# A change to a kernel

A Trainium2 kernel in raw Bass. Each change is traced through the code before it is run; then its result is given, and at the end why.

## The inputs

The reference program's inputs, by name, type and shape:

~~~text
L0_attn_x: float32 [1, 1024, 256]
L0_attn_Wq: float32 [256, 256]
L0_attn_Wk: float32 [64, 256]
L0_attn_Wv: float32 [64, 256]
L0_attn_Wo: float32 [256, 256]
L0_ffn_w_gate: float32 [256, 8]
L0_ffn_w1: float32 [8, 256, 512]
L0_ffn_w3: float32 [8, 256, 512]
L0_ffn_w2: float32 [8, 512, 256]
L1_attn_in_proj_w: float32 [10272, 256]
L1_attn_conv_w: float32 [6144, 1, 4]
L1_attn_conv_b: float32 [6144]
L1_attn_dt_bias: float32 [32]
L1_attn_A_log: float32 [32]
L1_attn_D: float32 [32]
L1_attn_norm_w: float32 [4096]
L1_attn_out_proj_w: float32 [256, 4096]
L1_ffn_w_gate: float32 [256, 1024]
L1_ffn_w_up: float32 [256, 1024]
L1_ffn_w_down: float32 [1024, 256]
~~~

## The kernel

This version passes the check below. Parts that the changes do not touch are left out, as marked.

~~~python
from contextlib import ExitStack
import concourse.bass as bass
from concourse import mybir
F32 = mybir.dt.float32
F32R = mybir.dt.float32r
BF16 = mybir.dt.bfloat16
U32 = mybir.dt.uint32
I32 = mybir.dt.int32
ALU = mybir.AluOpType
ACT = mybir.ActivationFunctionType
AX_X = mybir.AxisListType.X
P = 128
D = 256
S = 1024
TT = S // P
KD = D // P
BANK = 512
LN_EPS = 1e-5
class Space:
    def __init__(self, nc, ctx, prefix):
        self.nc, self.ctx, self.prefix, self.sems = nc, ctx, prefix, []
    def sb(self, name, shape, dt=F32):
        return self.ctx.enter_context(self.nc.sbuf_tensor(f"{self.prefix}_{name}", shape, dt))
    def ps(self, name, shape, dt=F32):
        return self.ctx.enter_context(self.nc.psum_tensor(f"{self.prefix}_{name}", shape, dt))
    def sem(self, name):
        self.sems.append(self.ctx.enter_context(self.nc.semaphore(f"{self.prefix}_{name}")))
        return self.sems[-1]
# ... lines 29 to 47 left out
        last = nc.vector.bn_stats(stats[:, t, :], x[:, t, :])
    return last
class LayerNorm:
    def __init__(self, sp, stats, banks, keep_f32=True, parts=None):
        self.banks = banks
        self.stats = stats
# ... lines 54 to 56 left out
        self.eps = sp.sb("ln_eps", [P, 1])
# ... lines 58 to 68 left out
    PAIRS = TT // 2
# ... lines 70 to 76 left out
        for half in range(2):
# ... lines 78 to 92 left out
        for half in range(2):
# ... lines 94 to 118 left out
EXPERTS = 8
# ... lines 120 to 128 left out
def moe_layer(nc, xres, stats, ident, route, w_gate, w1, w3, w2, rows, sums, pool_dma, tag):
    with ExitStack() as ctx:
        sp = Space(nc, ctx, tag)
# ... lines 132 to 134 left out
        eps = sp.sb("eps", [P, 1])
# ... lines 136 to 151 left out
        more = sp.sb("more_than", [P, EXPERTS, EXPERTS])
        count = sp.sb("items_of", [P, EXPERTS])
        upto = sp.sb("items_up_to", [P, EXPERTS])
        before = sp.sb("items_before", [P, EXPERTS])
# ... lines 156 to 179 left out
        out_ps = [sp.ps(f"out{b}", [P, BANK]) for b in range(2)]
# ... lines 181 to 234 left out
        def _(dve):
            step = 0
            def then(ins):
                nonlocal step
                step += 1
                ins.then_inc(q["router"], 1)
                dve.wait_ge(q["router"], step)
# ... lines 242 to 329 left out
            def weigh(i):
                b = i % 2
                dve.wait_ge(q["out_done"], i + 1)
                if i == 0:
                    dve.wait_ge(q["slot_w_done"], 1)
                if i >= 2:
                    dve.wait_ge(summed, 16 * (i - 1))
                nc.vector.tensor_scalar(y[b][:], out_ps[b][:, 0:D], slot_w[:, i:i + 1], None, ALU.mult).then_inc(q["y_done"], 1)
# ... lines 338 to 498 left out
def attention_layer(nc, xres, stats, ident, cos_t, sin_t, w_qkv, w_o, tag):
    with ExitStack() as ctx:
        sp = Space(nc, ctx, tag)
# ... lines 502 to 529 left out
        turn_ps = sp.ps("turn", [P, 4, P])
# ... lines 531 to 534 left out
        wh, wl = sp.sem("w_hi_done"), sp.sem("w_lo_done")
# ... lines 536 to 546 left out
        fin = sp.sem("added")
# ... lines 548 to 953 left out
def sparse_ffn_layer(nc, xres, stats, ident, w_gate, w_up, w_down, tag, is_last=False):
    with ExitStack() as ctx:
        sp = Space(nc, ctx, tag)
# ... lines 957 to 959 left out
        eps = sp.sb("eps", [P, 1])
# ... lines 961 to 984 left out
        out_ps = sp.ps("out", [P, D])
        w_parts = (("gate", 0), ("up", 0), ("gate", 1), ("up", 1), ("down", 0))
        loaded = {(n, c): sp.sem(f"{n}{c}_loaded") for n, c in w_parts}
        w_hi_done = sp.sem("w_hi_done")
        w_lo_done = {n: sp.sem(f"w_{n}_lo_done") for n in w_names}
        eps_done, mv_done, std_done, rstd_done = (sp.sem(n) for n in ("eps_done", "mv_done", "std_done", "rstd_done"))
        xn_done, x_turned, x_hi_done, x_lo_done = (sp.sem(n) for n in ("xn_done", "x_turned", "x_hi_done", "x_lo_done"))
        gate_done, up_done, silu_done, h_done = (sp.sem(n) for n in ("gate_done", "up_done", "silu_done", "h_done"))
        mag_done, sparse, steps = sp.sem("mag_done"), sp.sem("sparse"), sp.sem("sparsify_steps")
        h_turned, hT_hi_done, hT_lo_done = (sp.sem(n) for n in ("h_turned", "hT_hi_done", "hT_lo_done"))
        out_done, added = sp.sem("out_done"), sp.sem("added")
# ... lines 996 to 1024 left out
        def _(dve):
# ... lines 1026 to 1071 left out
            def add(t):
# ... lines 1073 to 1106 left out
            else:
# ... lines 1108 to 1110 left out
                dve.wait_ge(added, TT)
                token_stats(nc, stats, xres, (TT - 1,))
        @block.scalar
        def _(act):
            def split(n, c):
                act.wait_ge(loaded[n, c], 16)
                nc.scalar.copy(w_hi[n][:, :, part(n, c)], w_raw[n][:, :, part(n, c)]).then_inc(w_hi_done, 1)
            act.wait_ge(mv_done, TT)
            act.wait_ge(eps_done, 1)
            nc.scalar.activation(std[:], mv[:, :, 1], ACT.Sqrt, bias=eps[:]).then_inc(std_done, 1)
            split("gate", 0)
            split("up", 0)
            def x_high(t, b):
                act.wait_ge(x_turned, t + 1)
                nc.scalar.copy(xT_hi[b][:], xT_ps[:]).then_inc(x_hi_done, 1)
            def turned_high(t):
                for c in range(2):
# ... lines 1128 to 1130 left out
                    nc.scalar.copy(hT_hi[:, 4 * c:4 * c + 4, :], hT_ps[c][:]).then_inc(hT_hi_done, 1)
# ... lines 1132 to 1134 left out
            def body(t, b):
                first, last = static(t) and t == 0, static(t) and t == TT - 1
                for c in range(2):
                    act.wait_ge(gate_done, 2 * t + c + 1)
# ... lines 1139 to 1154 left out
        def _(pe):
            def turn_x(t, b):
# ... lines 1157 to 1161 left out
                last.then_inc(x_turned, 1)
            def ups(t, b, c, between=lambda: None):
# ... lines 1164 to 1167 left out
                for n, bank, done in (("gate", gate_ps[c], gate_done), ("up", up_ps[c], up_done)):
                    if static(t) and t == 0:
                        pe.wait_ge(w_lo_done[n], c + 1)
# ... lines 1171 to 1186 left out
            def down(t):
                pe.wait_ge(hT_lo_done, 2 * t + 2)
                if static(t) and t == 0:
                    pe.wait_ge(w_lo_done["down"], 1)
                else:
                    pe.wait_ge(added, t)
# ... lines 1193 to 1208 left out
HM = 32
PD = 128
NS_ = 128
G = 8
IN = HM * PD
# ... lines 1214 to 1216 left out
NORM_HEADS = IN // G // PD
NC = S // P
NORM_EPS = 1e-6
MASKED = -1e30
def conv_scalar(nc, out, ps, w, bias):
    return nc.scalar.activation(out, ps, ACT.Identity, bias=bias, scale=w(TAPS - 1))
# ... lines 1223 to 1225 left out
def mamba_layer(nc, xres, stats, ident, triangle, mask, in_w, conv_w, conv_b, dt_bias, a_log, d_skip, norm_w, out_w, tag):
    with ExitStack() as ctx:
        sp = Space(nc, ctx, tag)
        keep = dict(
            xhi=sp.sb("xnT_hi", [P, KD, S], F32R), xlo=sp.sb("xnT_lo", [P, KD, S], F32R),
            cT=sp.sb("cT", [P, G, S]),
            b_tok=sp.sb("b_tok", [P, G, NC - 1, NS_]),
# ... lines 1233 to 1248 stand in the diff
        dt, ncum, w_conv, b_conv = keep["dt"], keep["ncum"], keep["w_conv"], keep["b_conv"]
        wdt = sp.sb("w_dt", [P, KD, HM])
        wdt_hi = sp.sb("w_dt_hi", [P, KD, HM], F32R)
        wdt_lo = sp.sb("w_dt_lo", [P, KD, HM], F32R)
        bias = sp.sb("dt_bias", [P, HM])
        alog = sp.sb("a_log", [P, HM])
        a = sp.sb("a", [P, HM])
        tri = sp.sb("triangle", [P, P])
        ones = sp.sb("ones", [P, P])
        z = sp.sb("z", [P, NC, HM])
# ... lines 1259 to 1265 stand in the diff
        pre = [sp.sb(f"conv{n}", [P, S]) for n in range(2)]
        bT = [sp.sb(f"bT{b}", [P, S]) for b in range(2)]
        proj_ps = [sp.ps(f"proj{n}", [P, S]) for n in range(2)]
        turn_ps = [sp.ps(f"turn{n}", [P, 4, P]) for n in range(2)]
        cb_ps = [sp.ps(f"cb{n}", [P, 4, P]) for n in range(2)]
        ln = LayerNorm(sp, stats, [turn_ps_flat(t) for t in turn_ps + cb_ps], keep_f32=False, parts=(keep["xhi"], keep["xlo"]))
        small_in, wdt_in, wdt_split = sp.sem("small_in"), sp.sem("w_dt_in"), sp.sem("w_dt_split")
        w_in = [sp.sem(f"w_in{b}") for b in range(2)]
        w_hi_done, w_lo_done = sp.sem("w_hi_done"), sp.sem("w_lo_done")
# ... lines 1275 to 1280 stand in the diff
        ctx.callback(sp.clear_sems)
        block = ctx.enter_context(nc.Block())
        def edge(g):
            return (isinstance(g, int) and g == 0), (isinstance(g, int) and g == G - 1)
        def is_group(g, k):
# ... lines 1286 to 1294 left out
        def _(sync):
            sync.dma_start(wdt[:], in_w[:, DT0:DT0 + HM].rearrange("(k p) n -> p k n", p=P)).then_inc(wdt_in, 16)
# ... lines 1297 to 1299 left out
            for dst, src in small:
                sync.dma_start(dst, src).then_inc(small_in, 16)
# ... lines 1302 to 1304 left out
                    sync.dma_start(w_raw[b][:, :, n, :], src).then_inc(w_in[b], 16)
            load(0, 0)
            load(1, 1)
            load_head(sync, in_w, keep["w_raw"], 0, head_in)
            with sync.Fori(0, G // 2 - 1) as i:
# ... lines 1310 to 1319 stand in the diff
                pool.wait_ge(w_hi_done, g + 1)
                nc.gpsimd.tensor_tensor(w_lo[b][:], w_raw[b][:], f32(w_hi[b][:]), ALU.subtract).then_inc(w_lo_done, 1)
            with pool.Fori(0, G // 2) as i:
                for b in range(2):
                    low(2 * i + b, b)
            pool.wait_ge(head_split, 1)
            nc.gpsimd.tensor_tensor(keep["w_lo"][0][:], keep["w_raw"][:], f32(keep["w_hi"][0][:]),
                                    ALU.subtract).then_inc(head_split, 1)
        @block.vector
        def _(dve):
# ... lines 1330 to 1332 left out
            def then(ins):
                nonlocal n
                n += 1
                ins.then_inc(step, 1)
                dve.wait_ge(step, n)
            def step_sizes():
# ... lines 1339 to 1344 left out
                then(nc.vector.scalar_tensor_tensor(dt[:], z[:], 0.0, z2[:], ALU.max, ALU.add))
                then(nc.vector.scalar_tensor_tensor(adt[:], dt[:], -1.0, a[:].unsqueeze(1).broadcast_to(heads), ALU.mult, ALU.mult))
            def decays():
                dve.wait_ge(cum_mm, 1)
# ... lines 1349 to 1360 stand in the diff
                tile = HM + G * n + g
                for k in (2, 1, 0):
                    dve.wait_ge(first_tap, 2 * g + n + 1) if k == 2 else dve.wait_ge(tapped, 6 * g + 3 * n + 2 - k)
                    conv_tap(nc, pre[n][:], proj_ps[n][:], w(tile), k).then_inc(tapped, 1)
            def body(g, b):
                taps(g, 0)
                if is_group(g, 1):
                    decays()
                taps(g, 1)
# ... lines 1370 to 1376 stand in the diff
            nc.scalar.copy(wdt_hi[:], wdt[:]).then_inc(wdt_split, 1)
            def high(g, b):
                act.wait_ge(w_in[b], 32 * (g // 2 + 1) if isinstance(g, int) else 16 * (g - b) + 32)
                if not isinstance(g, int) or g >= 2:
                    act.wait_ge(projected, 2 * (g - 1))
                nc.scalar.copy(w_hi[b][:], w_raw[b][:]).then_inc(w_hi_done, 1)
            ln.scalar(nc, before_copies=lambda: high(0, 0))
            act.wait_ge(small_in, 7 * 16)
            def step_sizes():
                act.wait_ge(step, 2)
                nc.scalar.activation(z2[:], z2[:], ACT.Exp).then_inc(act_step, 1)
                act.wait_ge(consts, 1)
                act.wait_ge(act_step, 1)
                nc.scalar.activation(a[:], alog[:], ACT.Exp)
                nc.scalar.activation(z2[:], z2[:], ACT.Ln, bias=ones[:, 0:1]).then_inc(act_step, 1)
            def decays():
                act.wait_ge(step, 6)
                nc.scalar.activation(keep["to_end"][:], z2[:], ACT.Exp)
# ... lines 1395 to 1402 stand in the diff
                if not edge(g)[0]:
                    act.wait_ge(silu_done, 2 * g - 1 + n)
                conv_scalar(nc, pre[n][:].unsqueeze(1), proj_ps[n][:].unsqueeze(1), lambda k: w_conv[:, bass.ds(tile, 1), k],
                            b_conv[:, bass.ds(tile, 1)]).then_inc(first_tap, 1)
            def silu(g, b, n):
                act.wait_ge(tapped, 6 * g + 3 * n + 3)
# ... lines 1409 to 1414 left out
                nc.scalar.activation(out, pre[n][:].unsqueeze(1), ACT.Silu).then_inc(silu_done, 1)
            def copy_b(g):
                for half in range(2):
                    act.wait_ge(b_turned, 2 * g + half + 1)
                    c = 4 - half
                    nc.scalar.copy(b_tok[:, bass.ds(g, 1), 4 * half:4 * half + c, :],
                                   turn_ps[half][:, 0:c, :].unsqueeze(1)).then_inc(b_copied, 1)
            def copy_cb(g):
                for half in range(2):
                    act.wait_ge(cb_mm, 2 * g + half + 1)
                    nc.scalar.copy(cb[:, bass.ds(g, 1), 4 * half:4 * half + 4, :], cb_ps[half][:].unsqueeze(1)).then_inc(cb_copied, 1)
# ... lines 1426 to 1445 left out
            nc.scalar.copy(keep["w_hi"][0][:], keep["w_raw"][:]).then_inc(head_split, 1)
# ... lines 1447 to 1449 left out
        def _(pe):
            ln.tensor(nc, ident)
            def project(g, b, n):
                pe.wait_ge(w_lo_done, g + 1)
                pe.wait_ge(tapped, 6 * g - 3 + 3 * n) if not edge(g)[0] else None
# ... lines 1455 to 1462 left out
            def turn_b(g, b):
                pe.wait_ge(silu_done, 2 * g + 1)
                if is_group(g, 1):
                    pe.wait_ge(cumT_done, 2)
# ... lines 1467 to 1491 left out
            def running_sums():
                pe.wait_ge(consts, 1)
                pe.wait_ge(step, 4)
                flat = cb_ps[1][:].rearrange("p c n -> p (c n)")
                rhs = adt[:].rearrange("p c h -> p (c h)")
# ... lines 1497 to 1507 stand in the diff
                project(g, b, 0)
                if is_group(g, 1):
                    running_sums()
                if not first:
# ... lines 1512 to 1520 left out
            turn_b(G - 1, 1)
            products(G - 1, 1)
def load_head(sync, in_w, w_raw, n, loaded):
    for m, col in enumerate((X0, 0)):
        src = in_w[:, bass.ds(col + n * PD, PD)].rearrange("(k p) n -> p k n", p=P)
# ... lines 1526 to 1544 stand in the diff
        states = sp.sb("states", [P, NC - 1, PD])
        v = sp.sb("v", [P, NORM_HEADS + 2, S])
# ... lines 1547 to 1574 stand in the diff
        PAIRS = TT // 2
        OUT_PAIRS = ((0, None), (1, 2), (3, None), (None, None))
        SUMS = NORM_HEADS - 1
        def is_at(n, k):
            return isinstance(n, int) and n == k
        def after(n, k):
            return not isinstance(n, int) or n >= k
        def v_row(j):
            jn = j % NORM_HEADS
            return jn + 2 if jn >= 2 else 2 * (j // NORM_HEADS) + jn
        def heads(eng, body):
            for n in range(G):
                body(n, n, n // NORM_HEADS)
            with eng.Fori(1, HM // G - 1) as i:
                for j in range(G):
                    body(i * G + j, j, i * (G // NORM_HEADS) + j // NORM_HEADS)
            for n in range(HM - G, HM):
# ... lines 1592 to 1598 stand in the diff
                load_head(sync, in_w, w_raw, n, w_in[b])
            def load_out(gw):
                if after(gw, 1):
                    sync.wait_ge(q["out_mm"], PAIRS * gw)
                src = out_w[bass.ds(gw * NORM_HEADS * PD, NORM_HEADS * PD), :].rearrange("(j p) d -> p j d", p=P)
                sync.dma_start(w_out[:], src).then_inc(w_out_in, 16)
# ... lines 1605 to 1615 stand in the diff
        @block.gpsimd
# ... lines 1617 to 1635 stand in the diff
            def xend_of(n):
                if after(n, 1):
                    pool.wait_ge(q["state_mm"], n)
                for half in range(2):
                    cs = slice(4 * half, min(4 * half + 4, NC - 1))
                    pool.wait_ge(q["xdt_done"], 2 * n + half + 1)
                    nc.gpsimd.tensor_tensor(xend[:, cs, :], xdt[:, cs, :], to_end[:, cs, bass.ds(n, 1)]
                                            .broadcast_to([P, cs.stop - cs.start, PD]), ALU.mult).then_inc(q["xend_done"], 1)
            def sum_squares(n, j, gw):
                jn = j % NORM_HEADS
                if jn:
                    pool.wait_ge(q["squared"], n + 1)
                    pool.wait_ge(q["summed"], SUMS * gw + jn - 1)
                    nc.gpsimd.tensor_tensor(squares[:], squares[:], gs[j % 2][:], ALU.add).then_inc(q["summed"], 1)
            def scale_out(gw):
                pool.wait_ge(w_out_in, 16 * (gw + 1))
                nc.gpsimd.tensor_tensor(w_out[:], w_out[:], norm_w[:, bass.ds(gw * NORM_HEADS, NORM_HEADS)]
                                        .unsqueeze(2).broadcast_to([P, NORM_HEADS, D]), ALU.mult).then_inc(q["w_out_scaled"], 1)
# ... lines 1654 to 1670 stand in the diff
        def _(dve):
            def w(n):
                return lambda k: w_conv[:, bass.ds(n, 1), k]
            def tap(n, j, k):
                if k == 2:
                    dve.wait_ge(q["first_tap"], n + 1)
                else:
                    dve.wait_ge(q["tapped"], 3 * n + 2 - k)
                conv_tap(nc, xs[j % 2][:], proj_ps[:], w(n), k).then_inc(q["tapped"], 1)
            def scale_x(n):
                for half in range(2):
                    dve.wait_ge(q["x_turned"], 2 * n + half + 1)
                    if after(n, 1):
                        dve.wait_ge(q["state_mm"], n)
                        dve.wait_ge(q["xend_done"], 2 * n)
                    nc.vector.tensor_tensor(xdt[:, 4 * half:4 * half + 4, :], turn_ps[half][:],
                                            dt[:, 4 * half:4 * half + 4, bass.ds(n, 1)].broadcast_to([P, 4, PD]),
                                            ALU.mult).then_inc(q["xdt_done"], 1)
            def weigh(n, g, half):
                cs = slice(4 * half, 4 * half + 4)
                dve.wait_ge(q["decay_done"], 2 * n + half + 1)
                nc.vector.tensor_tensor(decay[:, cs, :], decay[:, cs, :], cb[:, g, cs, :], ALU.mult).then_inc(q["weighed"], 1)
            def scan_state(n, c):
                new = turn_ps[c // 4][:, c % 4, :]
                if c == 0:
                    dve.wait_ge(q["state_mm"], n + 1)
                    if after(n, 1):
                        dve.wait_ge(q["y_mm"], n)
                    nc.vector.tensor_copy(states[:, 0, :], new).then_inc(q["state_done"], 1)
                else:
                    dve.wait_ge(q["state_done"], (NC - 1) * n + c)
# ... lines 1702 to 1712 stand in the diff
                    dve.wait_ge(q["out_mm"], PAIRS * gw)
                nc.vector.tensor_tensor(v[:, v_row(j), :], xs[b][:], gs[b][:], ALU.mult).then_inc(q["v_done"], 1)
            def copy_sums(gw):
                dve.wait_ge(q["norm_mm"], gw + 1)
                if after(gw, 1):
                    dve.wait_ge(q["std_done"], gw)
                nc.vector.tensor_copy(sums[:], turn_ps[1][:, 3, 0:TT]).then_inc(q["sums_done"], 1)
            def norm(gw):
# ... lines 1721 to 1729 stand in the diff
                    last = nc.vector.scalar_tensor_tensor(xres[:, t, :], out[:, m, :], rnorm[:, t:t + 1],
                                                          xres[:, t, :], ALU.mult, ALU.add)
                last.then_inc(q["added"], 1)
            def body(n, j, gw):
# ... lines 1734 to 1756 stand in the diff
            for k in (2, 1, 0):
                tap(0, 0, k)
            scale_x(0)
            for half in range(2):
                weigh(0, 0, half)
# ... lines 1762 to 1764 left out
            for p in range(PAIRS):
                add_out(G - 1, p, tail_ps[p])
                dve.wait_ge(q["added"], PAIRS * (G - 1) + p + 1)
                token_stats(nc, stats, xres, (2 * p, 2 * p + 1))
        @block.scalar
        def _(act):
            def high(n, b):
                act.wait_ge(w_in[b], 32 * ((n + 1) // 2) if isinstance(n, int) else 16 * (n + b))
                if after(n, 2):
                    act.wait_ge(q["gate_projected"], n - 1)
                nc.scalar.copy(w_hi[b][:], w_raw[:]).then_inc(q["w_hi_done"], 1)
            def tap(n, j):
                act.wait_ge(q["x_projected"], n + 1)
                if after(n, 2):
                    act.wait_ge(q["v_done"], n - 1)
                conv_scalar(nc, xs[j % 2][:].unsqueeze(1), proj_ps[:].unsqueeze(1), lambda k: w_conv[:, bass.ds(n, 1), k],
                            b_conv[:, bass.ds(n, 1)]).then_inc(q["first_tap"], 1)
            def x_of(n, j):
                act.wait_ge(q["tapped"], 3 * n + 3)
                nc.scalar.activation(xs[j % 2][:], xs[j % 2][:], ACT.Silu).then_inc(q["x_done"], 1)
            def gate_of(n, j, gw):
                act.wait_ge(q["gate_projected"], n + 1)
                jn2 = (j - 2) % NORM_HEADS
                if after(n, 2):
                    if jn2 == 0:
                        act.wait_ge(q["v_done"], n - 1)
# ... lines 1791 to 1809 stand in the diff
                act.wait_ge(q["v_done"], n + 1)
                if jn == 0 and after(n, 1):
                    act.wait_ge(q["norm_mm"], gw)
                nc.scalar.activation((gs[j % 2] if jn else squares)[:], v[:, v_row(j), :], ACT.Square).then_inc(q["squared"], 1)
            def norm(gw):
                act.wait_ge(q["sums_done"], gw + 1)
                if after(gw, 1):
                    act.wait_ge(q["rnorm_done"], gw)
# ... lines 1818 to 1838 stand in the diff
        @block.tensor
        def _(pe):
            def project(n, j, m):
                b = j % 2
                if m == 0:
                    if after(n, 1):
                        pe.wait_ge(q["w_lo_done"], n)
                    if after(n, 1):
                        pe.wait_ge(q["gate_done"], n)
                else:
                    pe.wait_ge(q["tapped"], 3 * n + 3)
                for half in range(2):
                    cols = slice(half * BANK, (half + 1) * BANK)
                    for k in range(KD):
# ... lines 1853 to 1869 stand in the diff
                    pe.wait_ge(q["sums_done"], gw)
                if after(n, 1):
                    pe.wait_ge(q["state_done"], (NC - 1) * n)
                for half in range(2):
# ... lines 1874 to 1876 left out
                    last.then_inc(q["x_turned"], 1)
            def in_chunks(n):
                if after(n, 1):
                    pe.wait_ge(q["y_done"], n)
                for c in range(NC):
                    if c % 4 == 0:
                        pe.wait_ge(q["weighed"], 2 * n + c // 4 + 1)
                        pe.wait_ge(q["xdt_done"], 2 * n + c // 4 + 1)
                    last = nc.tensor.matmul(y_ps[:, c * P:(c + 1) * P], xdt[:, c, :], decay[:, c, :],
                                            start=(c % 4 == 0), stop=False, skip_group_check=True)
                last.then_inc(q["in_chunk"], 1)
            def new_states(n, g, sums_of):
                for c in range(NC - 1):
                    if c % 4 == 0:
                        pe.wait_ge(q["xend_done"], 2 * n + c // 4 + 1)
# ... lines 1892 to 1895 left out
                last.then_inc(q["state_mm"], 1)
            def from_states(n):
                pe.wait_ge(q["state_done"], (NC - 1) * (n + 1))
                pe.wait_ge(q["cgrow_done"], n + 1)
                for c in range(1, NC):
                    last = nc.tensor.matmul(y_ps[:, c * P:(c + 1) * P], states[:, c - 1, :], cgrow[:, (c - 1) * P:c * P],
                                            start=False, stop=True, skip_group_check=True)
                last.then_inc(q["y_mm"], 1)
            def norm_sums(gw):
                pe.wait_ge(q["summed"], SUMS * (gw + 1))
                for t in range(TT):
# ... lines 1907 to 1920 stand in the diff
                                            w_out[:, jn, :], start=(jn == 0), stop=(jn == NORM_HEADS - 1))
                if m == 1:
                    last.then_inc(q["out_mm"], 1)
            def body(n, j, gw):
                b = (j // NORM_HEADS + 1) % 2
                pairs = OUT_PAIRS[j % NORM_HEADS] if after(gw, 1) else (None, None)
# ... lines 1927 to 1954 stand in the diff
            for p in range(PAIRS):
                for m in range(2):
                    project_out(G - 1, (G - 1) % 2, p, m, tail_ps[p])
                if p == 0:
                    norm_sums(G - 1)
def routing_tables(nc, keep, xres, ident, stats, x, ident_in, triangle, places):
# ... lines 1961 to 1964 left out
    with ExitStack() as ctx:
        sp = Space(nc, ctx, "main")
# ... lines 1967 to 1977 left out
        def _(sync):
            sync.dma_start(xres[:], x.rearrange("b (t p) d -> p (b t) d", p=P)).then_inc(loaded, 16)
            sync.dma_start(ident[:], ident_in).then_inc(loaded, 16)
            sync.dma_start(eights[:], places.partition_broadcast(P)).then_inc(loaded, 16)
            sync.dma_start(upper_f[:], triangle).then_inc(upper_in, 16)
            sync.wait_ge(cleared, 1)
            for n in range(2):
                for scratch in route["dram"][n]:
                    sync.dma_start(scratch[S:ROWS, :], zeros[:]).then_inc(spare_rows, 16)
# ... lines 1987 to 1989 left out
        def _(pool):
            nc.gpsimd.memset(zeros[:], 0.0).then_inc(cleared, 1)
            nc.gpsimd.iota(counted[:], [[1, P]], base=0, channel_multiplier=0).then_inc(made, 1)
            nc.gpsimd.iota(tokens[:], [[0, CHOICES], [P, TT]], base=1, channel_multiplier=1).then_inc(made, 1)
            nc.gpsimd.iota(spares[:], [[0, 1]], base=S + 1, channel_multiplier=1).then_inc(made, 1)
# ... lines 1995 to 2008 left out
def macaron_kernel(nc, x, out, ident_in, triangle, mask, places, cos_t, sin_t, moe_gate, moe_w1, moe_w3, moe_w2,
                   w_qkv, w_o, ffn_gate, ffn_up, ffn_down, in_w, conv_w, conv_b, dt_bias, a_log, d_skip, norm_w, out_w):
    with ExitStack() as ctx:
        sp = Space(nc, ctx, "main")
        xres = sp.sb("residual", [P, TT, D])
        ident = sp.sb("ident", [P, P])
        stats = sp.sb("token_stats", [P, TT, 6])
# ... lines 2016 to 2028 left out
        with nc.Block() as block:
            @block.sync
            def _(sync):
                sync.dma_start(out.rearrange("b (t p) d -> p (b t) d", p=P), xres[:]).then_inc(stored, 16)
# ... lines 2033 to 2039 left out
    half = np.arange(ROT, dtype=np.float32)
# ... lines 2041 to 2071 left out
~~~

## The check

Each version is built for the chip and then run in the instruction-level simulator with its race detector on. The run must end, and the outputs must be finite and agree with the reference within bounds. A version can fail by a data race, a semaphore race, a deadlock, NaN or inf, wrong values, a read of memory that it has not written, or a refusal by the build. The simulator fills memory that was never written with NaN and refuses most reads of bytes that still belong to an earlier tile. The race detector takes semaphore waits and drains, with what follows from them, as order. Queue order serves between TensorE's matmuls and transposes, except in the row-tile case below; on another engine it does not order a compute instruction's write after an earlier compute instruction's read, whatever the distance. It also counts as data races, when nothing orders them, two engines on one PSUM bank and 32-partition quadrant, reads included; two matmuls from different row tiles of one tiling mode into one bank and quadrant; and two Pool instructions in which different Q7 cores both read or both write the same 16 partitions, the cores being counted from each operand's start partition. A wait on an engine's compute instruction covers its earlier compute instructions. Most reads of SBUF or PSUM bytes last written under another tensor's name are refused, padding included.

## Change 1, to the kernel above

~~~diff
--- before.py
+++ after.py
@@ -1233,16 +1233,17 @@
             cb=sp.sb("cb", [P, G, NC, P]),
             dt=sp.sb("dt", [P, NC, HM]), ncum=sp.sb("neg_cum", [P, NC, HM]),
             to_end=sp.sb("decay_to_end", [P, NC, HM]), chunk_decay=sp.sb("chunk_decay", [P, NC, HM]),
-            cumT=sp.sb("cumT", [P, S], F32R),
+            cum_all=sp.sb("cum_all", [P, S]),
             w_conv=sp.sb("w_conv", [P, CONV_TILES, TAPS]), b_conv=sp.sb("b_conv", [P, CONV_TILES]),
             d_skip=sp.sb("d_skip", [P, HM]), norm_w=sp.sb("norm_w", [P, HM]),
             w_raw=sp.sb("w_in", [P, KD, 2, P]),
             w_hi=[sp.sb(f"w_in_hi{b}", [P, KD, 2, P], F32R) for b in range(2)],
             w_lo=[sp.sb(f"w_in_lo{b}", [P, KD, 2, P], F32R) for b in range(2)],
         )
-        prepare(nc, xres, stats, ident, triangle, in_w, conv_w, conv_b, dt_bias, a_log, d_skip, norm_w, keep, tag + "_prep")
-        scan_heads(nc, xres, stats, ident, mask, in_w, out_w, keep, tag + "_scan")
-def prepare(nc, xres, stats, ident, triangle, in_w, conv_w, conv_b, dt_bias, a_log, d_skip, norm_w, keep, tag):
+        cums = nc.dram_tensor(f"{tag}_cums", (HM, S), F32).ap()
+        prepare(nc, xres, stats, ident, triangle, in_w, conv_w, conv_b, dt_bias, a_log, d_skip, norm_w, cums, keep, tag + "_prep")
+        scan_heads(nc, xres, stats, ident, in_w, out_w, cums, keep, tag + "_scan")
+def prepare(nc, xres, stats, ident, triangle, in_w, conv_w, conv_b, dt_bias, a_log, d_skip, norm_w, cums, keep, tag):
     with ExitStack() as ctx:
         sp = Space(nc, ctx, tag)
         cT, b_tok, cb = keep["cT"], keep["b_tok"], keep["cb"]
@@ -1259,7 +1260,8 @@
         z2 = sp.sb("z2", [P, NC, HM])
         adt = sp.sb("a_dt", [P, NC, HM])
         total = sp.sb("total", [P, NC, HM])
-        cstack = sp.sb("cum_stack", [P, NC, P])
+        cum_tok = sp.sb("cum_tok", [P, NC, HM])
+        cum_rows = sp.sb("cum_rows", [HM, S])
         w_raw = [sp.sb(f"w_bc{b}", [P, KD, 2, P]) for b in range(2)]
         w_hi = [sp.sb(f"w_bc_hi{b}", [P, KD, 2, P], F32R) for b in range(2)]
         w_lo = [sp.sb(f"w_bc_lo{b}", [P, KD, 2, P], F32R) for b in range(2)]
@@ -1275,6 +1277,7 @@
         dt_mm, cum_mm, cum_turned = sp.sem("dt_mm"), sp.sem("cum_mm"), sp.sem("cum_turned")
         step, act_step, cumT_done = sp.sem("vector_step"), sp.sem("scalar_step"), sp.sem("cumT_done")
         consts = sp.sem("consts")
+        cums_stored, cum_in = sp.sem("cums_stored"), sp.sem("cum_in")
         head_in, head_split = sp.sem("head_in"), sp.sem("head_split")
         projected, first_tap, tapped, silu_done = (sp.sem(n) for n in ("projected", "first_tap", "tapped", "silu_done"))
         b_turned, b_copied, cb_mm, cb_copied = (sp.sem(n) for n in ("b_turned", "b_copied", "cb_mm", "cb_copied"))
@@ -1310,10 +1313,14 @@
                 for b in range(2):
                     sync.wait_ge(w_lo_done, 2 * i + b + 1)
                     load(2 * i + b + 2, b)
+            sync.wait_ge(cumT_done, 2)
+            sync.dma_start(cums, cum_rows[:]).then_inc(cums_stored, 16)
+            sync.wait_ge(cums_stored, 16)
+            sync.dma_start(keep["cum_all"][:], cums[0, :].partition_broadcast(P)).then_inc(cum_in, 16)
+            sync.wait_ge(cum_in, 16)
         @block.gpsimd
         def _(pool):
             nc.gpsimd.memset(ones[:], 1.0).then_inc(consts, 1)
-            nc.gpsimd.memset(cstack[:], 0.0).then_inc(consts, 1)
             pool.wait_ge(wdt_split, 1)
             nc.gpsimd.tensor_tensor(wdt_lo[:], wdt[:], f32(wdt_hi[:]), ALU.subtract).then_inc(wdt_split, 1)
             def low(g, b):
@@ -1349,12 +1356,10 @@
                 flat = cb_ps[1][:].rearrange("p c n -> p (c n)")
                 cum = flat[:, 0:NC * HM].rearrange("p (c h) -> p c h", h=HM)
                 tot = flat[:, NC * HM:2 * NC * HM].rearrange("p (c h) -> p c h", h=HM)
-                dve.wait_ge(consts, 2)
                 then(nc.vector.tensor_scalar(ncum[:], cum, -1.0, None, ALU.mult))
                 nc.vector.tensor_copy(total[:], tot)
-                nc.vector.tensor_copy(cstack[:, :, 0:HM].bitcast(F32R), cum)
+                nc.vector.tensor_copy(cum_tok[:], cum)
                 then(nc.vector.tensor_tensor(z2[:], tot, ncum[:], ALU.add))
-                then(nc.vector.tensor_tensor(cstack[:, :, HM:2 * HM], cum, cstack[:, :, 0:HM], ALU.subtract))
             def w(tile):
                 return lambda k: w_conv[:, bass.ds(tile, 1), k]
             def taps(g, n):
@@ -1370,7 +1375,7 @@
                 if is_group(g, 0):
                     step_sizes()
             groups(dve, body)
-            dve.wait_ge(step, 7)
+            dve.wait_ge(step, 6)
         @block.scalar
         def _(act):
             act.wait_ge(wdt_in, 16)
@@ -1395,8 +1400,8 @@
                 nc.scalar.activation(keep["chunk_decay"][:], total[:], ACT.Exp)
                 for half in range(2):
                     act.wait_ge(cum_turned, half + 1)
-                    nc.scalar.copy(keep["cumT"][:, half * BANK:(half + 1) * BANK],
-                                   turn_ps[half][:].rearrange("p c n -> p (c n)")).then_inc(cumT_done, 1)
+                    nc.scalar.copy(cum_rows[:, half * BANK:(half + 1) * BANK],
+                                   turn_ps[half][0:HM].rearrange("p c n -> p (c n)")).then_inc(cumT_done, 1)
             def tap(g, n):
                 tile = HM + G * n + g
                 act.wait_ge(projected, 2 * g + n + 1)
@@ -1497,11 +1502,11 @@
                 nc.tensor.matmul(flat[:, 0:NC * HM], tri[:], rhs, start=True, stop=True)
                 nc.tensor.matmul(flat[:, NC * HM:2 * NC * HM], ones[:], rhs, start=True, stop=True).then_inc(cum_mm, 1)
             def turn_sums():
-                pe.wait_ge(step, 7)
+                pe.wait_ge(step, 6)
                 pe.wait_ge(b_copied, 2)
                 for half in range(2):
                     for c in range(4):
-                        last = nc.tensor.transpose(turn_ps[half][:, c, :], cstack[:, 4 * half + c, :], ident)
+                        last = nc.tensor.transpose(turn_ps[half][0:HM, c, :], cum_tok[:, 4 * half + c, :], ident)
                     last.then_inc(cum_turned, 1)
             def body(g, b):
                 first = edge(g)[0]
@@ -1526,19 +1531,19 @@
         sync.dma_start(w_raw[:, :, m, :], src).then_inc(loaded, 16)
 def turn_ps_flat(t):
     return t[:].rearrange("p c n -> p (c n)")
-def scan_heads(nc, xres, stats, ident, mask, in_w, out_w, keep, tag):
+def scan_heads(nc, xres, stats, ident, in_w, out_w, cums, keep, tag):
     with ExitStack() as ctx:
         sp = Space(nc, ctx, tag)
         xhi, xlo, cT, b_tok, cb = (keep[n] for n in ("xhi", "xlo", "cT", "b_tok", "cb"))
         dt, ncum, to_end, chunk_decay = (keep[n] for n in ("dt", "ncum", "to_end", "chunk_decay"))
-        cumT, w_conv, b_conv, d_skip, norm_w = (keep[n] for n in ("cumT", "w_conv", "b_conv", "d_skip", "norm_w"))
+        cum_all = keep["cum_all"]
+        w_conv, b_conv, d_skip, norm_w = (keep[n] for n in ("w_conv", "b_conv", "d_skip", "norm_w"))
         w_raw, w_hi, w_lo = keep["w_raw"], keep["w_hi"], keep["w_lo"]
         w_out = sp.sb("w_out", [P, NORM_HEADS, D])
         xs = [sp.sb(f"x{b}", [P, S]) for b in range(2)]
         gs = [sp.sb(f"gate{b}", [P, S]) for b in range(2)]
         xdt = sp.sb("x_dt", [P, NC, PD])
         xend = sp.sb("x_to_end", [P, NC - 1, PD])
-        sel = sp.sb("select", [P, P], F32R)
         grow = sp.sb("exp_cum", [P, S])
         cgrow = sp.sb("c_exp_cum", [P, S - P])
         decay = sp.sb("decay", [P, NC, P])
@@ -1547,28 +1552,25 @@
         squares = sp.sb("squares", [P, S])
         ones = sp.sb("ones", [P, 2])
         eps = sp.sb("eps", [P, 1])
+        landed = sp.sb("landed", [P, 1])
         sums = sp.sb("sums", [P, TT])
         std = sp.sb("std", [P, TT])
         rnorm = sp.sb("rnorm", [P, TT])
-        bmask = sp.sb("mask", [P, P], BF16)
-        bident = sp.sb("ident_bf16", [P, P], BF16)
-        mask_f32 = decay[:, 0, :]
         proj_ps = sp.ps("proj", [P, S])
         turn_ps = [sp.ps(f"turn{n}", [P, 4, P]) for n in range(2)]
         y_ps = sp.ps("y", [P, S])
-        cum_ps = sp.ps("cum", [P, 4, P])
-        out_ps = sp.ps("out", [P, 2, D])
-        tail_ps = [out_ps] + [proj_ps[:, n * BANK:(n + 1) * BANK].rearrange("p (m d) -> p m d", m=2) for n in range(2)]
-        tail_ps.append(cum_ps[:].rearrange("p (m c) n -> p m (c n)", m=2))
-        names = ("w_hi_done", "w_lo_done", "w_out_scaled", "consts", "selected", "x_projected", "first_tap", "tapped",
-                 "x_done", "gate_projected", "gate_done", "x_turned", "xdt_done", "xend_done", "cum_spread",
-                 "grow_done", "cum_masked", "decay_done", "cgrow_done", "weighed", "in_chunk", "state_mm",
+        out_ps = [sp.ps(f"out{b}", [P, 2, D]) for b in range(2)]
+        spare = [proj_ps[:, n * BANK:(n + 1) * BANK].rearrange("p (m d) -> p m d", m=2) for n in range(2)]
+        tail_ps = [out_ps[0], out_ps[1], *spare]
+        names = ("w_hi_done", "w_lo_done", "w_out_scaled", "consts", "x_projected", "first_tap", "tapped",
+                 "x_done", "gate_projected", "gate_done", "x_turned", "xdt_done", "xend_done",
+                 "grow_done", "decay_done", "cgrow_done", "weighed", "masked", "in_chunk", "state_mm",
                  "state_done", "y_mm", "y_done", "v_done", "squared", "summed", "norm_mm", "sums_done", "std_done",
                  "rnorm_done", "out_mm", "added")
         q = {n: sp.sem(n) for n in names}
         w_in = [sp.sem(f"w_in{b}") for b in range(2)]
         w_out_in = sp.sem("w_out_in")
-        mask_in = sp.sem("mask_in")
+        cum_in, grow_in = sp.sem("cum_in"), sp.sem("grow_in")
         ctx.callback(sp.clear_sems)
         block = ctx.enter_context(nc.Block())
         LAST = HM - 1
@@ -1592,7 +1594,15 @@
                 body(n, n % G, n // NORM_HEADS)
         @block.sync
         def _(sync):
-            sync.dma_start(mask_f32, mask).then_inc(mask_in, 16)
+            def spread(n, dst, landed):
+                sync.dma_start(dst[:].unsqueeze(1), cums[bass.ds(n, 1), :].partition_broadcast(P)).then_inc(landed, 16)
+            def load_cum(n):
+                sync.wait_ge(q["decay_done"], 2 * n)
+                spread(n, cum_all, cum_in)
+            def load_grow(n):
+                if after(n, 1):
+                    sync.wait_ge(q["cgrow_done"], n)
+                spread(n, grow, grow_in)
             def load(n, b):
                 if after(n, 2):
                     sync.wait_ge(q["w_lo_done"], n - 1)
@@ -1605,11 +1615,15 @@
             for n in range(G):
                 if n:
                     load(n, n % 2)
+                    load_cum(n)
+                load_grow(n)
                 if n == NORM_HEADS + 1:
                     load_out(0)
             with sync.Fori(1, HM // G) as i:
                 for j in range(G):
                     load(i * G + j, j % 2)
+                    load_cum(i * G + j)
+                    load_grow(i * G + j)
                     if j % NORM_HEADS == 1:
                         load_out(2 * i - 1 + j // NORM_HEADS)
             load_out(G - 1)
@@ -1617,19 +1631,18 @@
         def _(pool):
             nc.gpsimd.memset(ones[:], 1.0).then_inc(q["consts"], 1)
             nc.gpsimd.memset(eps[:], NORM_EPS).then_inc(q["consts"], 1)
-            nc.gpsimd.tensor_copy(bident[:], ident).then_inc(q["consts"], 1)
-            pool.wait_ge(mask_in, 16)
-            nc.gpsimd.tensor_copy(bmask[:], mask_f32).then_inc(q["consts"], 1)
+            masked_fill = nc.gpsimd.to_reg(MASKED)
             def low(n, b):
                 pool.wait_ge(q["w_hi_done"], n)
                 nc.gpsimd.tensor_tensor(w_lo[b][:], w_raw[:], f32(w_hi[b][:]), ALU.subtract).then_inc(q["w_lo_done"], 1)
-            def select(n):
+            def mask_later(n):
                 if after(n, 1):
-                    pool.wait_ge(q["cum_spread"], 2 * n)
-                nc.gpsimd.tensor_tensor(sel[:], ident[:, bass.ds(n, 1)].broadcast_to([P, P]),
-                                        ident[:, bass.ds(n + HM, 1)].broadcast_to([P, P]), ALU.add).then_inc(q["selected"], 1)
+                    pool.wait_ge(cum_in, 16 * n)
+                nc.gpsimd.tensor_tensor(landed[:], eps[:], eps[:], ALU.add)
+                nc.gpsimd.affine_select(cum_all[:], cum_all[:], [[0, NC], [1, P]], ALU.is_ge, masked_fill, base=0,
+                                        channel_multiplier=-1).then_inc(q["masked"], 1)
             def cgrow_of(n, g):
-                pool.wait_ge(q["grow_done"], 2 * n + 2)
+                pool.wait_ge(q["grow_done"], n + 1)
                 if after(n, 1):
                     pool.wait_ge(q["y_mm"], n)
                 nc.gpsimd.tensor_tensor(cgrow[:], cT[:, g, P:], grow[:, P:], ALU.mult).then_inc(q["cgrow_done"], 1)
@@ -1654,17 +1667,18 @@
             def body(n, j, gw):
                 if not (is_at(n, LAST) or is_at(n, LAST - 1)):
                     low(n + 2, j % 2)
-                    select(n + 2)
                 if j % NORM_HEADS == NORM_HEADS - 1:
                     scale_out(gw)
                 if not is_at(n, LAST):
                     cgrow_of(n + 1, (j + 1) % G)
+                    if not is_at(n, LAST - 1):
+                        mask_later(n + 2)
                     xend_of(n + 1)
                 sum_squares(n, j, gw)
             low(1, 1)
-            select(0)
+            mask_later(0)
             cgrow_of(0, 0)
-            select(1)
+            mask_later(1)
             xend_of(0)
             heads(pool, body)
         @block.vector
@@ -1702,11 +1716,13 @@
                     nc.vector.scalar_tensor_tensor(states[:, c, :], states[:, c - 1, :],
                                                    chunk_decay[:, c, bass.ds(n, 1)], new,
                                                    ALU.mult, ALU.add).then_inc(q["state_done"], 1)
-            def finish(n, j, gw):
-                b, jn = j % 2, j % NORM_HEADS
+            def skip(n, j):
+                b = j % 2
                 dve.wait_ge(q["y_mm"], n + 1)
                 nc.vector.scalar_tensor_tensor(xs[b][:], xs[b][:], d_skip[:, bass.ds(n, 1)], y_ps[:],
                                                ALU.mult, ALU.add).then_inc(q["y_done"], 1)
+            def gated(n, j, gw):
+                b, jn = j % 2, j % NORM_HEADS
                 dve.wait_ge(q["y_done"], n + 1)
                 dve.wait_ge(q["gate_done"], n + 1)
                 if jn == 2 and after(gw, 1):
@@ -1721,9 +1737,10 @@
                 dve.wait_ge(q["std_done"], gw + 1)
                 nc.vector.reciprocal(rnorm[:], std[:]).then_inc(q["rnorm_done"], 1)
                 dve.wait_ge(q["rnorm_done"], gw + 1)
-            def add_out(gw, p, out=out_ps):
+            def add_out(gw, p, out=None):
                 if p is None:
                     return
+                out = out_ps[p % 2] if out is None else out
                 dve.wait_ge(q["out_mm"], PAIRS * gw + p + 1)
                 for m in range(2):
                     t = 2 * p + m
@@ -1734,23 +1751,21 @@
                 pairs = OUT_PAIRS[j % NORM_HEADS] if after(gw, 1) else (None, None)
                 more = not is_at(n, LAST)
                 if more:
-                    tap(n + 1, j + 1, 2)
-                    tap(n + 1, j + 1, 1)
+                    for k in (2, 1, 0):
+                        tap(n + 1, j + 1, k)
                 for c in range(NC - 1):
                     scan_state(n, c)
-                    if more and c == 1:
-                        tap(n + 1, j + 1, 0)
-                    if more and c == 3:
-                        weigh(n + 1, (j + 1) % G, 0)
                 if pairs[0] == 0:
                     copy_sums(gw - 1)
                 if pairs[1] is not None:
                     add_out(gw - 1, pairs[0])
                 if more:
-                    weigh(n + 1, (j + 1) % G, 1)
-                finish(n, j, gw)
-                if not is_at(n, LAST):
+                    for half in range(2):
+                        weigh(n + 1, (j + 1) % G, half)
+                skip(n, j)
+                if more:
                     scale_x(n + 1)
+                gated(n, j, gw)
                 if pairs[0] == 0:
                     norm(gw - 1)
                 add_out(gw - 1, pairs[0] if pairs[1] is None else pairs[1])
@@ -1791,19 +1806,16 @@
                     else:
                         act.wait_ge(q["summed"], SUMS * (gw - (j % NORM_HEADS < 2)) + jn2)
                 nc.scalar.activation(gs[j % 2][:], proj_ps[:], ACT.Silu).then_inc(q["gate_done"], 1)
-            def grow_of(n, half):
-                act.wait_ge(q["cum_spread"], 2 * n + half + 1)
-                if after(n, 1):
-                    act.wait_ge(q["cgrow_done"], n)
-                nc.scalar.activation(grow[:, half * BANK:(half + 1) * BANK], cum_ps[:].rearrange("p c n -> p (c n)"),
-                                     ACT.Exp).then_inc(q["grow_done"], 1)
+            def grow_of(n):
+                act.wait_ge(grow_in, 16 * (n + 1))
+                nc.scalar.activation(grow[:], grow[:], ACT.Exp).then_inc(q["grow_done"], 1)
             def decay_of(n, half):
-                act.wait_ge(q["cum_masked"], 2 * n + half + 1)
+                act.wait_ge(q["masked"], n + 1)
                 if after(n, 1):
                     act.wait_ge(q["in_chunk"], n)
-                for c in range(4):
-                    m = 4 * half + c
-                    last = nc.scalar.activation(decay[:, m, :], cum_ps[:, c, :], ACT.Exp, bias=ncum[:, m, bass.ds(n, 1)])
+                for m in range(4 * half, 4 * half + 4):
+                    last = nc.scalar.activation(decay[:, m, :], cum_all[:, m * P:(m + 1) * P], ACT.Exp,
+                                                bias=ncum[:, m, bass.ds(n, 1)])
                 last.then_inc(q["decay_done"], 1)
             def square(n, j, gw):
                 jn = j % NORM_HEADS
@@ -1818,21 +1830,21 @@
                 nc.scalar.activation(std[:], sums[:], ACT.Sqrt, bias=eps[:], scale=1.0 / (NORM_HEADS * PD)).then_inc(q["std_done"], 1)
             def ahead(n, j, gw, norm_of=None):
                 tap(n, j)
+                grow_of(n)
                 for half in range(2):
-                    grow_of(n, half)
                     decay_of(n, half)
-                if norm_of is not None:
-                    norm(norm_of)
                 if after(n, 1) and not is_at(n, LAST):
                     high(n + 1, 1 - j % 2)
                 x_of(n, j)
                 gate_of(n, j, gw)
+                if norm_of is not None:
+                    norm(norm_of)
             def body(n, j, gw):
                 if not is_at(n, LAST):
                     ahead(n + 1, j + 1, gw + (j % NORM_HEADS == NORM_HEADS - 1), gw - 1 if j % NORM_HEADS == 0 and after(n, 1) else None)
                 square(n, j, gw)
             high(1, 1)
-            act.wait_ge(q["consts"], 4)
+            act.wait_ge(q["consts"], 2)
             ahead(0, 0, 0)
             heads(act, body)
             norm(G - 1)
@@ -1853,17 +1865,6 @@
                         last = matmul3(nc, proj_ps[:, cols], (w_hi[b][:, k, m, :], w_lo[b][:, k, m, :]),
                                        (xhi[:, k, cols], xlo[:, k, cols]), start=(k == 0), stop=(k == KD - 1))
                 last.then_inc(q[("x_projected", "gate_projected")[m]], 1)
-            def spread(n, half):
-                if half == 0:
-                    pe.wait_ge(q["selected"], n + 1)
-                if half or after(n, 1):
-                    pe.wait_ge(q["decay_done"], 2 * n + half)
-                nc.tensor.matmul(cum_ps[:].rearrange("p c n -> p (c n)"), sel[:], cumT[:, half * BANK:(half + 1) * BANK],
-                                 start=True, stop=True).then_inc(q["cum_spread"], 1)
-            def mask_out(n, half):
-                pe.wait_ge(q["grow_done"], 2 * n + half + 1)
-                nc.tensor.matmul(cum_ps[:], bident[:], bmask[:].unsqueeze(1).broadcast_to([P, 4, P]),
-                                 start=False, stop=True, skip_group_check=True).then_inc(q["cum_masked"], 1)
             def turn(n, j, gw):
                 pe.wait_ge(q["x_done"], n + 1)
                 if after(gw, 1) and (j - 1) % NORM_HEADS == 0:
@@ -1907,14 +1908,17 @@
                     last = nc.tensor.matmul(turn_ps[1][:, 3, t:t + 1], squares[:, t * P:(t + 1) * P], ones[:, 0:1],
                                             start=True, stop=True)
                 last.then_inc(q["norm_mm"], 1)
-            def project_out(gw, b, p, m, out=out_ps):
+            def project_out(gw, b, p, m, out=None):
                 if p is None:
                     return
                 if p == 0 and m == 0:
                     pe.wait_ge(q["w_out_scaled"], gw + 1)
                     pe.wait_ge(q["v_done"], NORM_HEADS * (gw + 1))
-                if m == 0 and out is out_ps and (p or after(gw, 1)):
-                    pe.wait_ge(q["added"], PAIRS * gw + p)
+                if m == 0 and out is None and (p >= 2 or after(gw, 1)):
+                    pe.wait_ge(q["added"], PAIRS * gw + p - 1)
+                if m == 0 and out is not None and p == 0:
+                    pe.wait_ge(q["added"], PAIRS * gw)
+                out = out_ps[p % 2] if out is None else out
                 cols = slice((2 * p + m) * P, (2 * p + m + 1) * P)
                 for jn in range(NORM_HEADS):
                     last = nc.tensor.matmul(out[:, m, :], v[:, v_row(b * NORM_HEADS + jn), cols],
@@ -1927,28 +1931,19 @@
                 more = not is_at(n, LAST)
                 if more:
                     project(n + 1, j + 1, 0)
-                    spread(n + 1, 0)
                 in_chunks(n)
                 new_states(n, j, gw - 1 if pairs[0] == 0 else None)
+                for m in range(2):
+                    project_out(gw - 1, b, pairs[0], m)
                 if more:
-                    mask_out(n + 1, 0)
-                project_out(gw - 1, b, pairs[0], 0)
-                if more:
-                    spread(n + 1, 1)
-                project_out(gw - 1, b, pairs[0], 1)
-                if more:
-                    mask_out(n + 1, 1)
                     project(n + 1, j + 1, 1)
                 from_states(n)
                 if more:
                     turn(n + 1, j + 1, gw)
                 for m in range(2):
                     project_out(gw - 1, b, pairs[1], m)
-            pe.wait_ge(q["consts"], 4)
+            pe.wait_ge(q["consts"], 2)
             project(0, 0, 0)
-            for half in range(2):
-                spread(0, half)
-                mask_out(0, half)
             project(0, 0, 1)
             turn(0, 0, 0)
             heads(pe, body)
~~~

### Trace

1. The hunks in order.
   - Keep and signatures: `cumT` becomes `cum_all` [P,S] F32; DRAM `cums` (32,1024) is added; `mask` leaves `scan_heads`.
   - Prepare buffers and semaphores: `cstack` becomes `cum_tok` [P,8,32] and `cum_rows` [32,1024]; `cums_stored` and `cum_in` are added.
   - Prepare sync: stores `cum_rows`, loads row 0 into `cum_all`. The Pool memset of `cstack` goes.
   - Prepare vector, scalar, tensor: one `then` and one `consts` wait go, step 7 becomes 6, transposes write `turn_ps[half][0:HM]`.
   - Scan buffers: `sel`, `bmask`, `bident`, `cum_ps` go; `landed`, two `out_ps`, `masked`, `cum_in`, `grow_in` come.
   - Scan sync: `load_cum` and `load_grow` join `load`, ahead of `load_out`.
   - Scan Pool: `select` becomes `mask_later`; `cgrow_of` waits `n + 1`.
   - Scan vector: `finish` splits into `skip` and `gated`; taps are regrouped; `add_out` alternates banks.
   - Scan scalar: `grow_of` and `decay_of` read SBUF; `norm` moves after `gate_of`.
   - Scan tensor: `spread` and `mask_out` go; `project_out` waits change.

2. Does step 6 cover the transposes? `running_sums` waits step 4. In `decays`, `ncum` gives 5 and `z2` gives 6. The `cum_tok` copy stands before the sixth increment, and a wait on an engine's compute instruction covers its earlier compute instructions, so `pe.wait_ge(step, 6)` covers it. `consts` now ends at 1, and every printed wait left in prepare asks 1. Closed.

3. Is row order right? Column 4*half+c of `cum_tok`, [128,32], is transposed to [32,128] and lands at column half*512 + c*128 of `cum_rows`, so row h holds head h in token order. The store waits `cumT_done` 2, the load waits `cums_stored` 16, and `cum_in` 16 is waited before the block ends. The Trainium skill's DMA page says that only the full increment means landed, which is what is waited. Closed.

4. Is the mask the right way round? The pattern gives i - p with `is_ge`, so targets i >= p stay and the rest take MASKED; the bias `ncum` is added and exp gives 0. The pattern counts 8*128 = 1024 elements, as `cum_all` does. Closed.

5. Are `cum_all` and `landed` guarded? `load_cum(1)` waits `decay_done` 2, which follows `masked` 1. `mask_later(1)` waits `cum_in` 16, and head n waits 16n. Each rewrite therefore follows the previous decays and the previous Pool pair. One access is less clear: `mask_later(0)` reads `eps`, which a Pool memset wrote, with no wait on `consts`. The instruction `low(1, 1)` lies between. Each core reads only partitions it wrote itself, and the stated detector rule names only a write after an earlier read as unordered. This stays as a small doubt.

6. Are the output banks right? Pair 0 waits `added` PAIRS*gw - 1, which covers the previous group's pair 2 on `out_ps[0]`. Pair 1 waits PAIRS*gw, covering the previous pair 3. Pair 2 waits PAIRS*gw + 1 and pair 3 waits PAIRS*gw + 2. Closed. In the tail, pair 0 waits 28, and pairs 1 to 3 use `out_ps[1]` and the `proj_ps` banks.

7. Does the reordered vector body stall? For n = 0, `scale_x(1)` needs `x_turned`, hence `x_done` 2, hence `tapped` 6, which body 0 supplies first. `gated(0)` needs `gate_done` 1. At a group start, `norm` on scalar now follows `gate_of(n+1)`, which needs `gate_projected` n+2; that needs, among others, the taps and pair 0's projection. `square(n)` follows with `v_done` n+1, given before vector waits `std_done`. Closed.

8. Does the sync queue stall at start? `load_grow(0)` has no wait. For n = 1: `load(1)`; `load_cum(1)` on `decay_done` 2; `load_grow(1)` on `cgrow_done` 1. Pool gives `masked` 1 after `low(1, 1)`, scalar makes grow 0 and decay 0, and `cgrow_of(0)` gives `cgrow_done` 1. This runs. Pool body(n) then issues `cgrow_of(n + 1)`, so body(0) brings `cgrow_done` to 2, body(1) to 3, body(2) to 4.

9. What changes around `load_out`? NORM_HEADS is 4096 // 8 // 128 = 4, so the line `if n == NORM_HEADS + 1: load_out(0)` fires at n = 5. Before it, sync must now pass `load(5)`, `load_cum(5)` and `load_grow(5)`. The last holds `sync.wait_ge(q["cgrow_done"], n)`, a wait for 5. Only `cgrow_of(4)` gives the fifth increment, and it stands in Pool body(3).

10. Can Pool body(3) reach `cgrow_of(4)`? Its order is `low(5, 1)`, then, since 3 % 4 == 3, `scale_out(0)`, and only then `cgrow_of(4, 4)`. `scale_out(0)` begins with `pool.wait_ge(w_out_in, 16 * (gw + 1))`, a wait for 16. The only instruction that raises `w_out_in` is the DMA in `load_out`, and its first call is `load_out(0)` at n = 5, behind `load_grow(5)` on sync.

11. Might another path close this? `load_cum(5)` needs `decay_done` 10, decay of head 4, which uses `masked` 5 from `mask_later(4)` in Pool body(2) and `in_chunk` 4; that passes. `load(5)` passes on `w_lo_done` 4. So sync stands at `cgrow_done` >= 5 with the value 4, and Pool stands at `w_out_in` >= 16 with the value 0. Neither sequencer passes its own wait. Before the change, sync's printed waits ahead of `load_out(0)` were those of `load(5)`, such as `w_lo_done` 4, with no grow load before it. The cycle needs no timing. The loop has the same shape: `load_out(1)` at head 9 follows `load_grow(9)`, which needs `cgrow_of(8)`, behind `scale_out(1)` in body(7).

12. Weighing: the unawaited `eps` read is only a doubt, since a Pool write precedes it with another instruction between. The ring of sync waiting for `cgrow_done` 5 and Pool waiting for `w_out_in` 16 is certain on every schedule, at head 3 of the first scan. The forecast is that the run stops there, with scalar, vector and tensor soon waiting behind it.

Verdict before the run: it deadlocks (chance of passing: 3 in 100).

### Result

The version failed with a data race.

~~~text
RaceCondition: Single-core race (core 0)
READ(ssm_scan_eps) without proper synchronization with prior op WRITE(ssm_scan_eps) which is Pool instruction #162, but this READ is only synchronized with Pool instructions through #160.
Prior Instruction I-12431 :  PL Memset out=[dt.float32@ssm_scan_eps_set:[[1, 128], [1, 1]]] mode=Const constant=897988541  update:S[ssm_scan_consts]++1
Current Instruction I-12436 :  PL TensorTensor out=[dt.float32@ssm_scan_landed_set:[[1, 128], [1, 1]]] in=[dt.float32@ssm_scan_eps_set:[[1, 128], [1, 1]], dt.float32@ssm_scan_eps_set:[[1, 128], [1, 1]]] op=AluOpType.add 
~~~

## Trying a fix

Step 5 raised this doubt: `I-12436` in `mask_later(0)` reads `eps` from `I-12431`, Pool #162, with order only through #160. Pool must await `consts` 2 first; its later reads follow. Steps 9 to 11 found the hidden ring: `load_out` must precede `load_grow`, in both places.

~~~diff
--- before.py
+++ after.py
@@ -1617,14 +1617,14 @@
                     load(n, n % 2)
                     load_cum(n)
-                load_grow(n)
                 if n == NORM_HEADS + 1:
                     load_out(0)
+                load_grow(n)
             with sync.Fori(1, HM // G) as i:
                 for j in range(G):
                     load(i * G + j, j % 2)
                     load_cum(i * G + j)
-                    load_grow(i * G + j)
                     if j % NORM_HEADS == 1:
                         load_out(2 * i - 1 + j // NORM_HEADS)
+                    load_grow(i * G + j)
             load_out(G - 1)
         @block.gpsimd
@@ -1677,4 +1677,5 @@
                 sum_squares(n, j, gw)
             low(1, 1)
+            pool.wait_ge(q["consts"], 2)
             mask_later(0)
             cgrow_of(0, 0)
~~~

Both memsets raise `consts` to 2, so the wait orders every `eps` read. `load_out(gw)` at head 4*gw+5 now waits only for `out_mm` from PE body 4*gw+2 and for `load_cum`, which Pool body 4*gw+2 and `in_chunks(4*gw+3)` serve. None needs `scale_out(gw)`, so the ring opens. No buffer is added. A further race hidden by the early stop remains the main risk. Chance of passing: 82 in 100.

The patched version passed the check.

The patched version passed, though it was not run on a chip. The wait cures the race; no run tested the `load_out` hunks alone. "Waits only for" omits `load`, which waits for `w_lo_done`. Given up: in the loop, `load_grow` at those heads now also stands behind the `out_mm` wait; `load_out(0)` has no such wait. `load_out` could also stand between `load` and `load_cum`.

## Why change 1 failed

The deciding rule comes from the check: semaphore waits and drains give order, and among compute instructions queue order serves only between TensorE's matmuls and transposes, except in the row-tile case. Before the change Pool never read `eps`; only scalar did, behind its own `consts` wait.

On a chip the reported read looks harmless. Both operands are `[P, 1]` from one start partition, so each Q7 core reads what it wrote. The Trainium skill's GPSIMD page describes staleness across different cores. No printed line uses the value of `landed` either, and scalar's `eps` reads follow its own `consts` wait. Not run on a chip.

The trace in hindsight. Step 5 found the exact read and dismissed it: "the stated detector rule names only a write after an earlier read as unordered". The check also says that waits and drains are order and exempts only TensorE, so a Pool read after a Pool write needs a wait or an explicit drain. `low(1, 1)` between them orders nothing, since the `w_hi_done` it waits for comes from scalar's `high(1, 1)`, which stands before scalar's `consts` wait. Matching cores is an argument about the chip. Head 1 does have a path: `cum_in` 16 follows `decay_done` 2, which follows scalar's `consts` wait; head 0 has none.

Step 12 then ranked this start-up race, present on every schedule, below a stall at head 3.

The ring in steps 9 to 11 recounts correctly: sync needs `cgrow_done` 5 before `load_out(0)`, while Pool needs `w_out_in` 16 before `cgrow_of(4)`. No run shows it, since the race came first. The patched version lacks it, because `load_out` there stands ahead of `load_grow` at the same head.

To carry over. When an instruction is added that reads what its own engine wrote, here a constant set by a Pool memset, look for a wait or drain that orders the write before the first read, because outside TensorE this check does not take queue order or an intervening instruction as order. Rank a start-up race ahead of a stall several heads later.
